# A change to a kernel

A Trainium2 kernel in raw Bass. Each change is traced through the code before it is run; then its result is given, and at the end why.

## The inputs

From the reference program:

~~~python
kernel_name = 'mk_xattn_ffn_d1_seqx_r4_9c85bd'
~~~

The reference program's inputs, by name, type and shape:

~~~text
x: float32 [8, 512, 256]
ctx_1024: float32 [8, 512, 256]
L0_xattn_Wq: float32 [256, 256]
L0_xattn_Wkv: float32 [256, 512]
L0_xattn_Wo: float32 [256, 256]
L0_xattn_rel_bias: float32 [32, 16]
L0_ffn_gate_weight: float32 [32, 256]
L0_ffn_e_score_correction_bias: float32 [32]
L0_ffn_experts_gate_up: float32 [32, 256, 256]
L0_ffn_experts_down: float32 [32, 256, 128]
L0_ffn_shared_gate_w: float32 [256, 256]
L0_ffn_shared_up_w: float32 [256, 256]
L0_ffn_shared_down_w: float32 [256, 256]
~~~

## The kernel

This version passes the check below. Parts that the changes do not touch are left out, as marked.

~~~python
import numpy as np
import concourse.bass as bass
import concourse.mybir as mybir
from contextlib import ExitStack
F32 = mybir.dt.float32
BF16 = mybir.dt.bfloat16
I32 = mybir.dt.int32
U32 = mybir.dt.uint32
ALU = mybir.AluOpType
ACT = mybir.ActivationFunctionType
X = mybir.AxisListType.X
P = 128
B, S, E = 8, 512, 256
H, D = 16, 16
TB = S // P
EC = E // P
# ... lines 17 to 32 left out
NE, TOPK, NG, TOPG, SCALE = 32, 6, 8, 4, 2.5
GS = NE // NG
FI, SI = 128, 256
REG = B * S + P
PADS = NE * REG
ROWW = E + 4
# ... lines 39 to 42 left out
    def __init__(self, sem, per=1, ahead=2):
        self.sem, self.per, self.ahead = sem, per, ahead
    def value(self, n, part=None):
        return (n + self.ahead) * self.per + (self.per if part is None else part)
def stand_alone(eng, passed):
    eng.sem_inc(passed, 1)
def build(nc, a, out):
    ctx = ExitStack()
    counts = []
    def sem(name):
        return ctx.enter_context(nc.semaphore(name))
    def count(name, per=1, ahead=2):
        c = Count(sem(name), per, ahead)
        counts.append(c)
        return c
    def dram(name, shape, dt):
        return nc.dram_tensor(name, shape, dt, kind="Internal").ap()
    with ctx:
        sc = dict(
# ... lines 62 to 67 left out
            x1=dram("x1", [B, P, TB, E], F32),
            base=dram("base", [B, P, TB, E], F32),
# ... lines 70 to 76 left out
        with ExitStack() as held:
            ident = held.enter_context(nc.sbuf_tensor("ident", [P, P], F32))
            identb = held.enter_context(nc.sbuf_tensor("identb", [P, P], BF16))
            with nc.sbuf_tensor("near", [P, H, NEAR_W], F32) as near:
# ... lines 81 to 83 left out
            with nc.sbuf_tensor("tiles", [1, 2, 2 * P], I32) as tiles:
                with nc.sbuf_tensor("weights", [P, NE * WE], F32) as weights:
# ... lines 86 to 88 left out
def prepare(nc, a, sc, counts, sem, passed, ident, identb, near):
    loaded, dve, pe, act, far_out, far_in = (sem("prep_" + n) for n in ("loaded", "dve", "pe", "act", "out", "in"))
    with (
        nc.sbuf_tensor("rel", [H, BUCKETS], F32) as rel,
        nc.sbuf_tensor("relmax", [H, 1], F32) as relmax,
        nc.sbuf_tensor("relT", [BUCKETS, H], F32) as relT,
        nc.sbuf_tensor("oh_diag", [BUCKETS, DIAG], F32) as oh_diag,
        nc.sbuf_tensor("oh_far", [BUCKETS, TB * S], F32) as oh_far,
        nc.sbuf_tensor("ediag", [H, DIAG], F32) as ediag,
        nc.sbuf_tensor("krows32", [KS - ROW_MAX, S], F32) as krows32,
        nc.sbuf_tensor("krows16", [KS - ROW_MAX, S], BF16) as krows16,
        nc.sbuf_tensor("fparts", [H, 3, TB * S], BF16) as fparts,
        nc.sbuf_tensor("frest", [H, 2, TB * S], F32) as frest,
        nc.psum_tensor("pt", [BUCKETS, H], F32) as pt,
        nc.psum_tensor("pd", [H, 512], F32) as pd,
        nc.psum_tensor("pf", [H, TB * S], F32) as pf,
# ... lines 105 to 160 left out
def project_counts(count, sem):
    return dict(
        weights=sem("pr_weights"), ones=sem("pr_ones"),
        x_in=[count(f"pr_x_in{u}", 16) for u in range(2)], c_in=[count(f"pr_c_in{u}", 16) for u in range(2)],
        parts_out=[count(f"pr_parts_out{u}", 16) for u in range(2)], v_out=[count(f"pr_v_out{u}", 16) for u in range(2)],
        stats=count("pr_stats", 8), rstd=count("pr_rstd", 2), xn=count("pr_xn", TB),
        tp=count("pr_tp", 2), xnT=count("pr_xnT", 2), mm=count("pr_mm", 4), part1=count("pr_part1", 4),
# ... lines 168 to 170 left out
def project(nc, a, sc, c, passed, ident):
    def pair(name, shape, dt=F32):
        return [es.enter_context(nc.sbuf_tensor(f"pr_{name}{u}", shape, dt)) for u in range(2)]
    with ExitStack() as es:
# ... lines 175 to 177 left out
        x, xn, xnT, cT = pair("x", [P, TB, E]), pair("xn", [P, TB, E]), pair("xnT", [P, EC, S]), pair("cT", [P, EC, S])
        st, mv, var, rstd = pair("st", [P, TB, 6]), pair("mv", [P, TB, 2]), pair("var", [P, TB]), pair("rstd", [P, TB])
        parts, vt, rest = pair("parts", [P, 4, 3, S], BF16), pair("vt", [P, TB, H, VW]), pair("rest", [P, S])
        tp = [es.enter_context(nc.psum_tensor(f"pr_tp{i}", [P, S], F32)) for i in range(EC)]
# ... lines 182 to 188 left out
        def _(sp):
            sp.dma_start(wq[:, :, :], a["wq"].rearrange("(c p) e -> p c e", p=P)).then_inc(c["weights"], 16)
            sp.dma_start(wkv[:, :, :], a["wkv"].rearrange("(c p) e -> p c e", p=P)).then_inc(c["weights"], 16)
            def load(n, u, it):
                sp.dma_start(x[u][:, :, :], x_rows[n]).then_inc(c["x_in"][u].sem, 16)
                sp.dma_start(cT[u][:, :, :], cT_cols[n]).then_inc(c["c_in"][u].sem, 16)
            def body(n, u, first, last, it):
                if first:
                    load(n, u, it)
                sp.wait_ge(c["part3"].sem, c["part3"].value(n))
                sp.dma_start(parts_d[bass.ds(n, 1)].rearrange("o p w s -> (o p) w s"),
                             parts[u][:, :, :, :].rearrange("p w t s -> p w (t s)")).then_inc(c["parts_out"][u].sem, 16)
                sp.wait_ge(c["v"].sem, c["v"].value(n))
                sp.dma_start(sc["v"][bass.ds(n, 1)].rearrange("o p k h w -> (o p) (k h w)"),
                             vt[u][:, :, :, :].rearrange("p k h w -> p (k h w)")).then_inc(c["v_out"][u].sem, 16)
            load(0, 0, 0)
            load(1, 1, 0)
            def step(n, u, it, last):
                body(n, u, False, last, it)
                if not last:
                    sp.wait_ge(c["xn"].sem, c["xn"].value(n))
                    sp.dma_start(x[u][:, :, :], x_rows[bass.ds(n + 2, 1)].rearrange("o p t e -> (o p) t e")).then_inc(c["x_in"][u].sem, 16)
                    sp.dma_start(cT[u][:, :, :], cT_cols[bass.ds(n + 2, 1)].rearrange("o p c s -> (o p) c s")).then_inc(c["c_in"][u].sem, 16)
# ... lines 212 to 227 left out
            def body(n, u):
                g.wait_ge(c["stats"].sem, c["stats"].value(n))
                stand_alone(g, passed)
                g.tensor_scalar(var[u][:, :], mv[u][:, :, 1], EPS, None, ALU.add).then_inc(c["rstd"].sem, 1)
                g.wait_ge(c["rstd"].sem, c["rstd"].value(n, 1))
                g.tensor_tensor(rstd[u][:, :], var[u][:, :], half[:, :], ALU.pow).then_inc(c["rstd"].sem, 1)
# ... lines 234 to 237 left out
        def _(v):
            def stats(n, u, it):
                v.wait_ge(c["x_in"][u].sem, c["x_in"][u].value(it))
                v.wait_ge(c["rstd"].sem, c["rstd"].value(n - 2))
                v.wait_ge(c["xn"].sem, c["xn"].value(n - 2))
# ... lines 243 to 248 left out
            def normalise(n, u):
                v.wait_ge(c["rstd"].sem, c["rstd"].value(n))
                v.wait_ge(c["tp"].sem, c["tp"].value(n - 2))
                for t in range(TB):
                    v.tensor_scalar(xn[u][:, t, :], x[u][:, t, :], mv[u][:, t, 0:1], rstd[u][:, t:t + 1],
                                    ALU.subtract, ALU.mult).then_inc(c["xn"].sem, 1)
# ... lines 255 to 267 left out
            def body(n, u, it, last):
                if not last:
                    stats(n + 1, 1 - u, it + u)
                split(n, u, it)
                if not last:
                    normalise(n + 1, 1 - u)
# ... lines 274 to 282 left out
                    s.wait_ge(c["tp"].sem, c["tp"].value(n, i + 1))
                    s.wait_ge(c["mm"].sem, c["mm"].value(n - 2, 2))
                    s.copy(xnT[u][:, i, :], tp[i][:, :]).then_inc(c["xnT"].sem, 1)
            def body(n, u, it, last):
                s.wait_ge(c["parts_out"][u].sem, c["parts_out"][u].value(it - 1))
                for w in range(4 + 1):
                    if w < 4:
                        s.wait_ge(c["mm"].sem, c["mm"].value(n, w + 1))
                        s.copy(parts[u][:, w, 0, :], qk[w][:, :]).then_inc(c["part1"].sem, 1)
                    if w >= 1:
                        s.wait_ge(c["rest"].sem, c["rest"].value(n, w))
                        s.copy(parts[u][:, w - 1, 1, :], rest[(w - 1) % 2][:, :]).then_inc(c["part2"].sem, 1)
                if not last:
                    xnT_out(n + 1, 1 - u)
                s.wait_ge(c["v_out"][u].sem, c["v_out"][u].value(it - 1))
                for i in range(2):
                    s.wait_ge(c["vmm"].sem, c["vmm"].value(n, i + 1))
                    s.copy(vt[u][:, 2 * i:2 * i + 2, :, 0:D],
                           vp[i][:, :, :].rearrange("p k (h d) -> p k h d", h=H)).then_inc(c["v"].sem, 1)
# ... lines 302 to 312 left out
                    t_.wait_ge(c["xn"].sem, c["xn"].value(n))
# ... lines 314 to 316 left out
                    last.then_inc(c["tp"].sem, 1)
# ... lines 318 to 370 left out
def attend(nc, a, sc, c, passed, ident, identb, near):
    with ExitStack() as es:
        def sb(name, shape, dt=F32):
            return es.enter_context(nc.sbuf_tensor("at_" + name, shape, dt))
        def ps(name, shape, dt=F32):
            return es.enter_context(nc.psum_tensor("at_" + name, shape, dt))
# ... lines 377 to 384 left out
        res, x1 = sb("res", [P, TB, E]), sb("x1", [P, TB, E])
# ... lines 386 to 398 left out
        def _(sp):
            sp.dma_start(wo[:, :, :], a["wo"].rearrange("(c p) e -> p c e", p=P)).then_inc(c["once"], 16)
            for u in range(2):
                sp.dma_start(ks[ROW_MAX:KS, u, :, :], sc["krows"].rearrange("r (o s) -> r o s", o=1).to_broadcast([KS - ROW_MAX, H, S])).then_inc(c["rows"], 16)
                sp.dma_start(qs[ROW_FAR:KS, u, :, :], sc["far"].rearrange("p k h s -> (p k) h s")).then_inc(c["rows"], 16)
# ... lines 404 to 408 left out
            def maxima(n, i):
# ... lines 410 to 413 left out
                sp.dma_start(qs[ROW_MAX:ROW_FAR, put(n), H // 2 * i:H // 2 * (i + 1), :].rearrange("t o h s -> t (o h s)"),
                             sc["negmax"][bass.ds(n, 1), :, NH2 * i:NH2 * (i + 1)].rearrange("o t c q -> (o t) (c q)")).then_inc(c["nm_in"][i].sem, 16)
            def v_group(n, g):
                sp.dma_start(vt[:, :, 4 * g:4 * g + 4, :].rearrange("p k h w -> p k (h w)"),
                             sc["v"][bass.ds(n, 1), :, :, 4 * g:4 * g + 4, :].rearrange("o p k h w -> (o p) k (h w)")).then_inc(c["v_in"][g].sem, 16)
            def store(n):
                sp.wait_ge(c["x1"].sem, c["x1"].value(n))
                sp.dma_start(sc["x1"][bass.ds(n, 1)].rearrange("o p t e -> (o p) t e"), x1[:, :, :]).then_inc(c["x1_out"].sem, 16)
            def residual(n):
                sp.wait_ge(c["x1"].sem, c["x1"].value(n - 1))
                sp.dma_start(res[:, :, :], x_rows[bass.ds(n, 1)].rearrange("o p t e -> (o p) t e")).then_inc(c["res"].sem, 16)
# ... lines 425 to 452 left out
        def _(v):
# ... lines 454 to 471 left out
            def normalise(n, g):
                v.wait_ge(c["op"].sem, c["op"].value(n, g + 1))
                heads = mp[:, :, :].rearrange("p t (h w) -> p t h w", w=VW)
                v.wait_ge(c["on"].sem, c["on"].value(n, g))
                v.reciprocal(rc[:, :, :], heads[:, :, :, D]).then_inc(c["rc"].sem, 1)
                v.wait_ge(c["rc"].sem, c["rc"].value(n, g + 1))
                v.wait_ge(c["onp"].sem, c["onp"].value(n - 1))
                v.tensor_tensor(on[:, :, 4 * g * D:4 * (g + 1) * D].rearrange("p t (h d) -> p t h d", d=D), heads[:, :, :, 0:D],
                                rc[:, :, :].rearrange("p t (h o) -> p t h o", o=1).to_broadcast([P, TB, 4, D]), ALU.mult).then_inc(c["on"].sem, 1)
            def add_residual(n, i):
# ... lines 482 to 485 left out
                v.tensor_add(x1[:, 2 * i:2 * i + 2, :], mp[:, :, :].rearrange("p a b -> p (a b)").rearrange("p (t e) -> p t e", e=E),
                             res[:, 2 * i:2 * i + 2, :]).then_inc(c["x1"].sem, 1)
# ... lines 488 to 513 left out
        def _(s):
# ... lines 515 to 518 left out
            def o_out(n, g):
                s.wait_ge(c["pv"].sem, c["pv"].value(n, 4 * g + 4))
                s.wait_ge(c["op"].sem, c["op"].value(n, g - 1))
                s.copy(o_sb[g % 2][:, :], op[:, :]).then_inc(c["o"].sem, 1)
            def onT_out(n, i):
                s.wait_ge(c["onp"].sem, c["onp"].value(n, i + 1))
                s.wait_ge(c["wo"].sem, c["wo"].value(n - 1))
                s.copy(onT[:, i, :], mp[:, :, :].rearrange("p a b -> p (a b)")).then_inc(c["onT"].sem, 1)
            def nmT_out(n, i):
                s.wait_ge(c["nmp"].sem, c["nmp"].value(n, i + 1))
                s.wait_ge(c["nm_out"][i].sem, c["nm_out"][i].value(n - 1))
                s.copy(nmT[:, i, :, :].rearrange("c t q -> c (t q)"), mpb[0:NH2, 0:3 * P]).then_inc(c["nmT"].sem, 1)
# ... lines 531 to 553 left out
        def _(g_):
            def batch(n):
                for k in range(CH):
# ... lines 557 to 560 left out
                    g_.tensor_tensor(pr[k % 4][:, :, lo:hi], pr[k % 4][:, :, lo:hi], near[:, h:h + 2, at:at + hi - lo],
                                     ALU.mult).then_inc(c["mul"].sem, 1)
# ... lines 563 to 565 left out
        def _(t):
# ... lines 567 to 611 left out
            def project_out(n, i):
                if i == 0:
                    t.wait_ge(c["onT"].sem, c["onT"].value(n))
                else:
                    t.wait_ge(c["x1"].sem, c["x1"].value(n, 1))
# ... lines 617 to 629 left out
            def batch(n, first, last):
                for k in range(CH):
# ... lines 632 to 653 left out
                    if k in AT_O:
                        g = AT_O.index(k)
                        def read():
                            if g == 0:
                                t.wait_ge(c["x1"].sem, c["x1"].value(n - 1))
# ... lines 659 to 666 left out
            t.wait_ge(c["rows"], 64)
# ... lines 668 to 672 left out
            with t.Fori(1, B - 1) as n:
# ... lines 674 to 676 left out
            o_back(B - 1, 3, lambda: t.wait_ge(c["on"].sem, c["on"].value(B - 1, 3)))
            for i in range(EC):
                on_back(B - 1, i)
            for i in range(2):
                project_out(B - 1, i)
def route_counts(count, sem):
# ... lines 683 to 694 stand in the diff
    with ExitStack() as es:
        def sb(name, shape, dt=F32):
            return es.enter_context(nc.sbuf_tensor("rt_" + name, shape, dt))
        def pair(name, shape, dt=F32):
            return [sb(f"{name}{u}", shape, dt) for u in range(2)]
        def ps(name, shape, dt=F32):
            return es.enter_context(nc.psum_tensor("rt_" + name, shape, dt))
        gate, wsh, wsd = sb("gate", [P, EC, NE]), sb("wsh", [P, EC, 2 * SI]), sb("wsd", [P, SI // P, E])
# ... lines 703 to 709 stand in the diff
        ex, sig, sfc = sb("ex", [P, TB, NE]), sb("sig", [P, TB, NE]), sb("sfc", [P, TB, NE])
        gmax, gcmp, geq, rank = sb("gmax", [P, TB, NG]), sb("gcmp", [P, TB, NG, NG]), sb("geq", [P, TB, NG, NG]), sb("rank", [P, TB, NG])
        cand, left, top = sb("cand", [P, TB, NE + 8]), sb("left", [P, TB, NE + 8]), sb("top", [P, TB, 8])
        sel, selb, wgt = sb("sel", [P, TB, NE]), sb("selb", [P, TB, NE], BF16), sb("wgt", [P, TB, NE])
        wsum, winv = sb("wsum", [P, TB]), sb("winv", [P, TB])
        cnt, key, ktop = sb("cnt", [P, TB + 1, NE]), sb("key", [P, TB, NE]), sb("ktop", [P, TB, 8])
        hit, dst = sb("hit", [P, TB, TOPK, NE]), sb("dst", [P, TB, TOPK], I32)
        sg, h, hT = pair("sg", [P, SI]), pair("h", [P, SI]), pair("hT", [P, SI // P, P])
        padrow, padidx = sb("padrow", [P, ROWW]), sb("padidx", [P, NE], U32)
        ends, starts, ntile = sb("ends", [P, NE]), sb("starts", [P, NE]), sb("ntile", [P, NE])
        nti, zero = sb("nti", [P, NE], I32), sb("zero", [P, NE])
        index, ind, ind2 = sb("index", [P, 2]), sb("ind", [P, 2, NE]), sb("ind2", [P, 2, NE])
        num, start, tab_i = sb("num", [P, 2]), sb("start", [P, 2]), sb("tab_i", [P, 2, 2], I32)
        tp = [ps(f"tp{i}", [P, S]) for i in range(EC)]
        lp = ps("l", [P, 4, TB, NE])
        up = [ps(f"up{i}", [P, 2, SI]) for i in range(2)]
# ... lines 726 to 731 stand in the diff
                              (ebias, a["ebias"].to_broadcast([P, NE])), (earlier, a["earlier"].rearrange("p (i j) -> p i j", j=NG)),
                              (regions, a["regions"]), (before32, a["before"])):
# ... lines 734 to 754 stand in the diff
            sp.dma_start(sc["tiletab"].rearrange("w p c -> p w c"), tab_i[:, :, :]).then_inc(c["tab"], 16)
            sp.wait_ge(c["tab"], 16)
            sp.dma_start(tiles[:, :, :], sc["tiletab"].rearrange("w p c -> (w p c)").rearrange("(o w i) -> o w i", o=1, w=2)).then_inc(c["tiles"], 16)
            sp.wait_ge(c["padrow"], 1)
            sp.dma_start(sc["slots"][PADS:PADS + P, :], padrow[:, :]).then_inc(c["dummy"], 16)
            sp.wait_ge(c["tiles"], 16)
            sp.wait_ge(c["dummy"], 16)
        @block.gpsimd
        def _(g):
# ... lines 764 to 769 left out
            for u in range(2):
                g.memset(rows[u][:, :, :, :], 0.0).then_inc(init, 1)
            g.memset(padrow[:, :], 0.0).then_inc(init, 1)
            g.iota(dst[:, :, :], [[P, TB], [B * S, TOPK]], base=0, channel_multiplier=1).then_inc(init, 1)
            g.iota(index[:, :], [[1, 2]], base=0, channel_multiplier=2, allow_small_or_imprecise_dtypes=True).then_inc(init, 1)
            g.wait_ge(init, 10)
            g.memset(padrow[:, E + 1:E + 2].bitcast(I32), 1 << 20).then_inc(c["padrow"], 1)
            def norm(n, u):
                g.wait_ge(c["stats"].sem, c["stats"].value(n))
                stand_alone(g, passed)
# ... lines 780 to 800 stand in the diff
                g.indirect_dma_start(sc["slots"], bass.IndirectOffsetOnAxis(ap=padidx[:, e:e + 1], axis=0),
                                     padrow[:, :], None).then_inc(c["pads"], 16)
            for u in range(2):
                g.wait_ge(c["scat"][u].sem, c["scat"][u].value(B // 2 - 1))
            g.wait_ge(c["pads"], 16 * NE)
        @block.vector
        def _(v):
            def scattered(u, it):
                if not isinstance(it, int) or it:
                    v.wait_ge(c["scat"][u].sem, c["scat"][u].value(it - 1))
            def stats(n, u, it):
                v.wait_ge(c["x_in"][u].sem, c["x_in"][u].value(it))
                v.wait_ge(c["xn"].sem, c["xn"].value(n - 2))
                for t in range(TB):
                    v.bn_stats(st[u][:, t, :], x[u][:, t, :]).then_inc(c["stats"].sem, 1)
                v.wait_ge(c["stats"].sem, c["stats"].value(n, TB))
# ... lines 817 to 832 stand in the diff
                    if len(ops) == TB:
                        stand_alone(v, passed)
# ... lines 835 to 840 stand in the diff
                last1 = lambda ap: ap.rearrange("p t (g o) -> p t g o", o=1)
                step(lambda: v.tensor_scalar(sig[:, :, :], ex[:, :, :], 1.0, None, ALU.add))
                step(lambda: v.reciprocal(sig[:, :, :], sig[:, :, :]))
                step(lambda: v.tensor_tensor(sfc[:, :, :], sig[:, :, :],
                                             ebias[:, :].rearrange("p (o e) -> p o e", o=1).to_broadcast([P, TB, NE]), ALU.add))
                step(lambda: v.tensor_reduce(gmax[:, :, :], groups(sfc[:, :, :]), X, ALU.max))
                gi = last1(gmax[:, :, :]).to_broadcast([P, TB, NG, NG])
                gj = gmax[:, :, :].rearrange("p t (o g) -> p t o g", o=1).to_broadcast([P, TB, NG, NG])
# ... lines 849 to 873 left out
                step(lambda: v.tensor_tensor(key[:, :, :], lp[:, 1, :, :], cnt[:, 0:TB, :], ALU.add))
                step(lambda: v.scalar_tensor_tensor(key[:, :, :], key[:, :, :], 1.0,
                                                    regions[:, :].rearrange("p (o e) -> p o e", o=1).to_broadcast([P, TB, NE]), ALU.add, ALU.add))
                step(lambda: v.tensor_tensor(key[:, :, :], key[:, :, :], sel[:, :, :], ALU.mult))
                step(*[lambda t=t: v.max(ktop[:, t, :], key[:, t, :]) for t in range(TB)])
                scattered(u, it)
                step(lambda: v.tensor_scalar(slots[u][:, :, :], ktop[:, :, 0:TOPK], -1.0, None, ALU.add),
                     lambda: v.tensor_tensor(hit[:, :, :, :], key[:, :, :].rearrange("p t (o e) -> p t o e", o=1).to_broadcast([P, TB, TOPK, NE]),
                                             last1(ktop[:, :, 0:TOPK]).to_broadcast([P, TB, TOPK, NE]), ALU.is_equal),
                     lambda: v.tensor_copy(rows[u][:, :, :, E + 1].bitcast(I32), dst[:, :, :]))
                step(lambda: v.tensor_tensor(hit[:, :, :, :], hit[:, :, :, :],
# ... lines 885 to 920 stand in the diff
            done = [0]
            def step(op):
                if done[0]:
                    v.wait_ge(end, done[0])
                op().then_inc(end, 1)
                done[0] += 1
            v.tensor_scalar(num[:, :], index[:, :], 0.5, None, ALU.mult).then_inc(c["init"], 1)
            v.wait_ge(c["init"], 12)
            step(lambda: v.scalar_tensor_tensor(padidx[:, :], last, num[:, 0:1], regions[:, :], ALU.add, ALU.add))
            step(lambda: v.tensor_scalar(nti[:, :], last, float(P - 1), None, ALU.add))
# ... lines 931 to 938 left out
            step(lambda: v.tensor_reduce(start[:, :], ind2[:, :, :], X, ALU.add))
            step(lambda: v.tensor_scalar(tab_i[:, 1, :], num[:, :], float(NE - 1), float(WE), ALU.min, ALU.mult))
            step(lambda: v.tensor_sub(start[:, :], index[:, :], start[:, :]))
            step(lambda: v.tensor_scalar(start[:, :], start[:, :], float(P), None, ALU.mult))
            step(lambda: v.scalar_tensor_tensor(start[:, :], num[:, :], float(REG), start[:, :], ALU.mult, ALU.add))
            step(lambda: v.tensor_scalar(tab_i[:, 0, :], start[:, :], float(PADS), None, ALU.min))
            assert done[0] == T_LAST
        @block.scalar
        def _(s):
            def xT_out(n, u):
                for i in range(EC):
# ... lines 950 to 976 stand in the diff
                t_.wait_ge(c["xn"].sem, c["xn"].value(n))
# ... lines 978 to 988 stand in the diff
                last.then_inc(c["lg"].sem, 1)
            def shared_up(n, u, t):
                t_.wait_ge(c["h"].sem, c["h"].value(n, t - 1))
                for i in range(EC):
                    last = t_.matmul(up[t % 2][:, :, :].rearrange("p a b -> p (a b)"), xT[u][:, i, t * P:(t + 1) * P], wsh[:, i, :],
                                     start=(i == 0), stop=(i == EC - 1))
                last.then_inc(c["up"].sem, 1)
            def hidden_back(n, t):
                t_.wait_ge(c["h"].sem, c["h"].value(n, t + 1))
                t_.wait_ge(c["hT"].sem, c["hT"].value(n, t))
                for i in range(SI // P):
                    last = t_.transpose(hp[:, i, :], h[t % 2][:, i * P:(i + 1) * P], ident[:, :])
                last.then_inc(c["ht"].sem, 1)
            def shared_down(n, t):
                t_.wait_ge(c["hT"].sem, c["hT"].value(n, t + 1))
                t_.wait_ge(c["base"].sem, c["base"].value(n, t - 1))
                for i in range(SI // P):
                    last = t_.matmul(dp[t % 2][:, 0:E], hT[t % 2][:, i, :], wsd[:, i, :], start=(i == 0), stop=(i == SI // P - 1))
                last.then_inc(c["dn"].sem, 1)
            def counts(n):
                t_.wait_ge(c["r"].sem, c["r"].value(n, R_SELECTED))
# ... lines 1010 to 1038 stand in the diff
def expert_counts(count, sem):
    def each(name, per=1, ahead=2, ring=2):
        return [count(f"ex_{name}{u}", per, ahead) for u in range(ring)]
    return dict(
        weights=sem("ex_weights"), x_in=each("x_in", 16, ring=XR), y_out=each("y_out", 16, 0, YR),
        tp=each("tp"), xT=each("xT"), up=each("up"), silu=each("silu"), h=each("h"),
        ht=each("ht"), hT=each("hT"), dn=each("dn"), y=each("y"),
    )
def experts(nc, a, sc, c, passed, ident, tiles, weights):
    with ExitStack() as es:
        def ring(k, name, shape, dt=F32):
            return [es.enter_context(nc.sbuf_tensor(f"ex_{name}{u}", shape, dt)) for u in range(k)]
        def banks(name):
            return [es.enter_context(nc.psum_tensor(f"ex_{name}{u}", [P, 512], F32)) for u in range(2)]
        x, xT = ring(XR, "x", [P, ROWW]), ring(2, "xT", [P, EC, P])
        sg, h, hT, y = ring(2, "sg", [P, FI]), ring(2, "h", [P, FI]), ring(2, "hT", [FI, P]), ring(YR, "y", [P, E])
        tp, up, hp, dp = banks("tp"), banks("up"), banks("hp"), banks("dp")
# ... lines 1056 to 1058 left out
        def step(name, v):
            return c[name][v % len(c[name])]
        def fixed(it):
            return lambda name, v: step(name, v).value((U * it + v) // len(c[name]))
        def loop(eng, body, peel=1):
            for n in range(peel * U):
                body(n % U, n // U, fixed(n // U), n < U, False)
            with eng.Fori(peel, TILES // U - 1) as it:
                held = {}
                def at(name, v):
                    k, ring = step(name, v), len(c[name])
                    key = (k.per, k.ahead, ring, v // ring)
                    if key not in held:
                        held[key] = eng.snap(k.value(it * (U // ring) + v // ring))
                    return held[key]
                for u in range(U):
                    body(u, it, at, False, False)
            for u in range(U):
                body(u, TILES // U - 1, fixed(TILES // U - 1), False, True)
# ... lines 1078 to 1080 left out
        def _(sp):
            def load(n, u):
                sp.dma_start(x[u][:, :], sc["slots"][bass.ds(entry(sp, 0, n, PADS), P), :]).then_inc(c["x_in"][u].sem, 16)
            for u in range(U):
                load(u, u)
            def body(u, it, at, first, last):
                if not last:
                    sp.wait_ge(step("y_out", u).sem, at("y_out", u))
                    load(it * U + (U + u), u)
# ... lines 1090 to 1092 left out
            def body(u, it, at, first, last):
                g.wait_ge(step("y", u).sem, at("y", u))
                stand_alone(g, passed)
                g.indirect_dma_start(sc["y"], bass.IndirectOffsetOnAxis(ap=x[u][:, E + 1:E + 2].bitcast(U32), axis=0),
                                     y[u % YR][:, :], None, bounds_check=NY - 1, oob_is_err=False).then_inc(step("y_out", u).sem, 16)
# ... lines 1098 to 1101 left out
        def _(s):
            def hT_out(v, at, first):
                s.wait_ge(step("ht", v).sem, at("ht", v))
                if not (first and v < 2):
                    s.wait_ge(step("dn", v - 2).sem, at("dn", v - 2))
                s.copy(hT[v % 2][:, :], hp[v % 2][:, 0:P]).then_inc(step("hT", v).sem, 1)
            def xT_out(v, at):
                s.wait_ge(step("tp", v).sem, at("tp", v))
                s.copy(xT[v % 2][:, :, :], tp_[v % 2]).then_inc(step("xT", v).sem, 1)
            def body(u, it, at, first, last):
                s.wait_ge(step("up", u).sem, at("up", u))
                s.activation(sg[u % 2][:, :], up_[u % 2][:, 0, :], ACT.Silu).then_inc(step("silu", u).sem, 1)
                if not (last and u >= U - 2):
                    xT_out(u + 2, at)
                if u or not first:
                    hT_out(u - 1, at, first)
# ... lines 1118 to 1122 left out
        def _(v):
            def weigh(w, at, used):
                v.wait_ge(step("dn", w).sem, at("dn", w))
                if used:
                    v.wait_ge(step("y_out", w).sem, at("y_out", w - YR))
                v.tensor_scalar(y[w % YR][:, :], dp[w % 2][:, 0:E], x[w % U][:, E:E + 1], None, ALU.mult).then_inc(step("y", w).sem, 1)
            def body(u, it, at, first, last):
                w = u - 2
                v.wait_ge(step("silu", u).sem, at("silu", u))
                v.tensor_tensor(h[u % 2][:, :], sg[u % 2][:, :], up_[u % 2][:, 1, :], ALU.mult).then_inc(step("h", u).sem, 1)
                if w >= 0 or not first:
                    weigh(w, at, not first or w >= YR)
# ... lines 1135 to 1138 left out
        def _(t):
            def x_back(v, at):
                t.wait_ge(step("x_in", v).sem, at("x_in", v))
                for i in range(EC):
                    last = t.transpose(tp_[v % 2][:, i, :], x[v % U][:, i * P:(i + 1) * P], ident[:, :])
                last.then_inc(step("tp", v).sem, 1)
            def weights_of(n):
                return entry(t, 1, n, (NE - 1) * WE)
            def down(v, at, w, first):
                t.wait_ge(step("hT", v).sem, at("hT", v))
                if not (first and v < 2):
                    t.wait_ge(step("y", v - 2).sem, at("y", v - 2))
                t.matmul(dp[v % 2][:, 0:E], hT[v % 2][:, :], weights[:, bass.ds(w + EC * 2 * FI, E)],
                         start=True, stop=True).then_inc(step("dn", v).sem, 1)
            held = {}
            def h_back(v, at):
                t.wait_ge(step("h", v).sem, at("h", v))
                t.transpose(hp[v % 2][:, 0:P], h[v % 2][:, :], ident[:, :]).then_inc(step("ht", v).sem, 1)
            def body(u, it, at, first, last):
                if u == 0 and not first:
                    for d in (-2, -1):
                        held[d] = weights_of(it * U + d)
                held[u] = weights_of(it * U + u)
                t.wait_ge(step("xT", u).sem, at("xT", u))
                for i in range(EC):
                    mm = t.matmul(up[u % 2][:, 0:2 * FI], xT[u % 2][:, i, :],
                                  weights[:, bass.ds(held[u] + i * 2 * FI, 2 * FI)], start=(i == 0), stop=(i == EC - 1))
                mm.then_inc(step("up", u).sem, 1)
                if not (last and u >= U - 2):
                    x_back(u + 2, at)
                if u or not first:
                    h_back(u - 1, at)
                if u >= 2 or not first:
                    down(u - 2, at, held[u - 2], first)
# ... lines 1173 to 1180 left out
def combine_counts(count, sem):
    return dict(b_in=[count(f"co_b_in{u}", 16) for u in range(4)], y_in=[count(f"co_y_in{u}", 16) for u in range(4)],
                out=[count(f"co_out{u}", 16) for u in range(4)],
                add=count("co_add", TOPK), addp=count("co_addp", TOPK))
def combine(nc, a, sc, c, out):
    U = 4
    with ExitStack() as es:
# ... lines 1188 to 1195 left out
        def _(sp):
            def load(it, u):
                sp.dma_start(acc[u][:, :], sc["base"][bass.ds(it, 1), :, u, :].rearrange("o p e -> (o p) e")).then_inc(c["b_in"][u].sem, 16)
                sp.dma_start(y[u][:, :, :], y_rows[bass.ds(it * TB + u, 1)].rearrange("o p j e -> (o p) j e")).then_inc(c["y_in"][u].sem, 16)
# ... lines 1200 to 1206 left out
        def _(s):
            with s.Fori(0, B) as it:
                for u in range(U):
                    k = sum_sem(u)
                    s.wait_ge(k.sem, k.value(it * 2 + u // 2))
                    s.dma_start(out_rows[bass.ds(it * TB + u, 1)].rearrange("o p e -> (o p) e"), acc[u][:, :]).then_inc(c["out"][u].sem, 16)
            for u in range(U):
                s.wait_ge(c["out"][u].sem, c["out"][u].value(B - 1))
        def sums(eng, k, odd):
            with eng.Fori(0, B) as it:
                for half in range(2):
                    u, m = 2 * half + odd, it * 2 + half
                    eng.wait_ge(c["b_in"][u].sem, c["b_in"][u].value(it))
                    eng.wait_ge(c["y_in"][u].sem, c["y_in"][u].value(it))
                    for j in range(TOPK):
                        if j:
                            eng.wait_ge(k.sem, k.value(m, j))
                        eng.tensor_tensor(acc[u][:, :], acc[u][:, :], y[u][:, j, :], ALU.add).then_inc(k.sem, 1)
# ... lines 1225 to 1243 left out
        before=np.triu(np.ones((P, P), np.float32), 1),
        earlier=np.broadcast_to((g[None, :] < g[:, None]).astype(np.float32).reshape(1, -1), (P, NG * NG)).copy(),
        regions=np.broadcast_to(np.arange(NE, dtype=np.float32)[None, :] * REG, (P, NE)).copy(),
    )
def arrays_of(i):
# ... lines 1249 to 1251 left out
    shared = np.concatenate([n("L0_ffn_shared_gate_w"), n("L0_ffn_shared_up_w")])
    return dict(
# ... lines 1254 to 1259 left out
        shared=t(shared.reshape(2 * SI, EC, P).transpose(2, 1, 0)),
# ... lines 1261 to 1273 left out
~~~

## The check

Each version is built for the chip and then run in the instruction-level simulator with its race detector on. The run must end, and the outputs must be finite and agree with the reference within bounds. A version can fail by a data race, a semaphore race, a deadlock, NaN or inf, wrong values, a read of memory that it has not written, or a refusal by the build. The simulator fills memory that was never written with NaN and refuses most reads of bytes that still belong to an earlier tile. The race detector takes semaphore waits and drains, with what follows from them, as order. Queue order serves between TensorE's matmuls and transposes, except in the row-tile case below; on another engine it does not order a compute instruction's write after an earlier compute instruction's read, whatever the distance. It also counts as data races, when nothing orders them, two engines on one PSUM bank and 32-partition quadrant, reads included; two matmuls from different row tiles of one tiling mode into one bank and quadrant; and two Pool instructions in which different Q7 cores both read or both write the same 16 partitions, the cores being counted from each operand's start partition. A wait on an engine's compute instruction covers its earlier compute instructions. Most reads of SBUF or PSUM bytes last written under another tensor's name are refused, padding included.

## Change 1, to the kernel above

~~~diff
--- before.py
+++ after.py
@@ -683,12 +683,12 @@
     return dict(
         once=sem("rt_once"), init=sem("rt_init"), end=sem("rt_end"), pads=sem("rt_pads"), padrow=sem("rt_padrow"),
         tab=sem("rt_tab"), tiles=sem("rt_tiles"), dummy=sem("rt_dummy"),
-        x_in=[count(f"rt_x_in{u}", 16) for u in range(2)], base_out=[count(f"rt_base_out{u}", 16) for u in range(2)],
+        x_in=[count(f"rt_x_in{u}", 16) for u in range(2)], base_in=[count(f"rt_base_in{u}", 16) for u in range(2)], base_out=[count(f"rt_base_out{u}", 16) for u in range(2)],
         scat=[count(f"rt_scat{u}", 16 * TB * TOPK, 0) for u in range(2)],
         stats=count("rt_stats", 8), rstd=count("rt_rstd", 2), xn=count("rt_xn", TB), tp=count("rt_tp", 2),
         xT=count("rt_xT", 2), lg=count("rt_lg"), ex=count("rt_ex"), r=count("rt_r", R_STEPS),
         cnt=count("rt_cnt"), up=count("rt_up", TB), silu=count("rt_silu", TB), h=count("rt_h", TB),
-        ht=count("rt_ht", TB), hT=count("rt_hT", TB), dn=count("rt_dn", TB), base=count("rt_base", TB),
+        ht=count("rt_ht", TB), hT=count("rt_hT", TB), dn=count("rt_dn", TB), base=count("rt_base", TB), rows=count("rt_rows", TB),
     )
 R_STEPS = 46
 def route(nc, a, sc, c, passed, ident, tiles, weights, weights_in):
@@ -703,7 +703,7 @@
         ebias, earlier, regions = sb("ebias", [P, NE]), sb("earlier", [P, NG, NG]), sb("regions", [P, NE])
         before, ones = sb("before", [P, P], BF16), sb("ones", [P, P], BF16)
         before32, half = sb("before32", [P, P]), sb("half", [P, TB])
-        x, rows, xT = pair("x", [P, TB, E]), pair("rows", [P, TB, TOPK, ROWW]), pair("xT", [P, EC, S])
+        x, xn, rows, xT = pair("x", [P, TB, E]), pair("xn", [P, TB, E]), pair("rows", [P, TB, TOPK, ROWW]), pair("xT", [P, EC, S])
         st, mv, var, rstd = pair("st", [P, TB, 6]), pair("mv", [P, TB, 2]), pair("var", [P, TB]), pair("rstd", [P, TB])
         base = pair("base", [P, TB, E])
         slots = pair("slots", [P, TB, TOPK], U32)
@@ -726,6 +726,14 @@
         hp = ps("h", [P, 2 * SI // P, P])
         dp = [ps(f"d{i}", [P, 2 * E]) for i in range(2)]
         block = es.enter_context(nc.Block())
+        def loop(eng, body):
+            for u in range(2):
+                body(u, u, 0, u == 0, False)
+            with eng.Fori(1, B // 2 - 1) as it:
+                for u in range(2):
+                    body(it * 2 + u, u, it, False, False)
+            for u in range(2):
+                body(B - 2 + u, u, B // 2 - 1, False, True)
         @block.sync
         def _(sp):
             for dst_, src in ((gate, a["gateT"].rearrange("(c p) e -> p c e", p=P)), (wsh, a["shared"]), (wsd, a["shared_dn"]),
@@ -734,21 +742,27 @@
                 sp.dma_start(dst_[tuple(slice(None) for _ in dst_.shape)], src).then_inc(c["once"], 16)
             def load(n, u):
                 sp.dma_start(x[u][:, :, :], sc["x1"][bass.ds(n, 1)].rearrange("o p t e -> (o p) t e")).then_inc(c["x_in"][u].sem, 16)
-            def step(n, u, last):
+            def load_base(n, u):
+                sp.dma_start(base[u][:, :, :], sc["x1"][bass.ds(n, 1)].rearrange("o p t e -> (o p) t e")).then_inc(c["base_in"][u].sem, 16)
+            def store_base(n, u, it):
                 sp.wait_ge(c["base"].sem, c["base"].value(n))
                 sp.dma_start(sc["base"][bass.ds(n, 1)].rearrange("o p t e -> (o p) t e"), base[u][:, :, :]).then_inc(c["base_out"][u].sem, 16)
+            def body(n, u, it, first, last):
                 if not last:
                     sp.wait_ge(c["xn"].sem, c["xn"].value(n))
                     load(n + 2, u)
-            load(0, 0)
-            load(1, 1)
+                if not first:
+                    store_base(n - 1, 1 - u, it + u - 1)
+                    sp.wait_ge(c["base_out"][1 - u].sem, c["base_out"][1 - u].value(it + u - 1))
+                    if not (last and u):
+                        load_base(n + 1, 1 - u)
+            for u in range(2):
+                load(u, u)
+                load_base(u, u)
             for e in range(0, NE, 4):
                 sp.dma_start(weights[:, e * WE:(e + 4) * WE], a["experts"][:, e * WE:(e + 4) * WE]).then_inc(weights_in, 16)
-            with sp.Fori(0, B // 2 - 1) as it:
-                for u in range(2):
-                    step(it * 2 + u, u, False)
-            for u in range(2):
-                step(B - 2 + u, u, True)
+            loop(sp, body)
+            store_base(B - 1, 1, B // 2 - 1)
             for u in range(2):
                 sp.wait_ge(c["base_out"][u].sem, c["base_out"][u].value(B // 2 - 1))
             sp.wait_ge(c["end"], T_LAST)
@@ -780,21 +794,19 @@
                 g.tensor_scalar(var[u][:, :], mv[u][:, :, 1], EPS, None, ALU.add).then_inc(c["rstd"].sem, 1)
                 g.wait_ge(c["rstd"].sem, c["rstd"].value(n, 1))
                 g.tensor_tensor(rstd[u][:, :], var[u][:, :], half[:, :], ALU.pow).then_inc(c["rstd"].sem, 1)
-            def body(n, u, last):
-                if not last:
-                    norm(n + 1, 1 - u)
+            def body(n, u, it, first, last):
                 g.wait_ge(c["r"].sem, c["r"].value(n))
+                g.wait_ge(c["rows"].sem, c["rows"].value(n))
                 stand_alone(g, passed)
                 for t in range(TB):
                     for j in range(TOPK):
                         g.indirect_dma_start(sc["slots"], bass.IndirectOffsetOnAxis(ap=slots[u][:, t, j:j + 1], axis=0),
                                              rows[u][:, t, j, :], None).then_inc(c["scat"][u].sem, 16)
+                    if t == 0 and not last:
+                        norm(n + 2, u)
             norm(0, 0)
-            with g.Fori(0, B // 2 - 1) as it:
-                for u in range(2):
-                    body(it * 2 + u, u, False)
-            body(B - 2, 0, False)
-            body(B - 1, 1, True)
+            norm(1, 1)
+            loop(g, body)
             g.wait_ge(c["end"], 1)
             g.wait_ge(c["padrow"], 1)
             for e in range(NE):
@@ -817,16 +829,25 @@
                 stand_alone(v, passed)
                 for t in range(TB):
                     v.bn_aggr(mv[u][:, t, :], st[u][:, t, :]).then_inc(c["stats"].sem, 1)
-            def normalise(n, u, it):
+            def normalise(n, u):
                 v.wait_ge(c["rstd"].sem, c["rstd"].value(n))
-                scattered(u, it)
+                v.wait_ge(c["rows"].sem, c["rows"].value(n - 2))
                 v.wait_ge(c["tp"].sem, c["tp"].value(n - 2))
                 for t in range(TB):
-                    v.tensor_scalar(rows[u][:, t, :, 0:E], x[u][:, t:t + 1, :].to_broadcast([P, TOPK, E]), mv[u][:, t, 0:1],
+                    v.tensor_scalar(xn[u][:, t, :], x[u][:, t, :], mv[u][:, t, 0:1],
                                     rstd[u][:, t:t + 1], ALU.subtract, ALU.mult).then_inc(c["xn"].sem, 1)
-            def choose(n, u, it):
+            def gate_hidden(n, t):
+                v.wait_ge(c["silu"].sem, c["silu"].value(n, t + 1))
+                v.wait_ge(c["ht"].sem, c["ht"].value(n, t - 1))
+                v.tensor_tensor(h[t % 2][:, :], sg[t % 2][:, :], up[t % 2][:, 1, :], ALU.mult).then_inc(c["h"].sem, 1)
+            def add_shared(n, u, it, t):
+                if t == 0:
+                    v.wait_ge(c["base_in"][u].sem, c["base_in"][u].value(it))
+                v.wait_ge(c["dn"].sem, c["dn"].value(n, t + 1))
+                v.tensor_tensor(base[u][:, t, :], dp[t % 2][:, 0:E], base[u][:, t, :], ALU.add).then_inc(c["base"].sem, 1)
+            def choose(n, u, it, between):
                 k = c["r"]
-                done = [0]
+                done, calls = [0], [0]
                 def step(*ops):
                     if done[0]:
                         v.wait_ge(k.sem, k.value(n, done[0]))
@@ -835,6 +856,8 @@
                     for op in ops:
                         op().then_inc(k.sem, 1)
                         done[0] += 1
+                    calls[0] += 1
+                    between.get(calls[0], lambda: None)()
                 v.wait_ge(k.sem, k.value(n - 1))
                 v.wait_ge(c["ex"].sem, c["ex"].value(n))
                 groups = lambda ap: ap.rearrange("p t (g s) -> p t g s", s=GS)
@@ -885,36 +908,29 @@
                                              wgt[:, :, :].rearrange("p t (o e) -> p t o e", o=1).to_broadcast([P, TB, TOPK, NE]), ALU.mult),
                      lambda: v.tensor_scalar(dst[:, :, :], dst[:, :, :], float(S), None, ALU.add))
                 step(lambda: v.tensor_reduce(rows[u][:, :, :, E], hit[:, :, :, :], X, ALU.add))
-                assert done[0] == R_STEPS, done
-            def shared(n, u, it):
-                v.wait_ge(c["base_out"][u].sem, c["base_out"][u].value(it - 1))
-                for t in range(TB + 1):
-                    if t < TB:
-                        v.wait_ge(c["silu"].sem, c["silu"].value(n, t + 1))
-                        v.wait_ge(c["ht"].sem, c["ht"].value(n, t - 1))
-                        v.tensor_tensor(h[t % 2][:, :], sg[t % 2][:, :], up[t % 2][:, 1, :], ALU.mult).then_inc(c["h"].sem, 1)
-                    if t:
-                        v.wait_ge(c["dn"].sem, c["dn"].value(n, t))
-                        v.tensor_tensor(base[u][:, t - 1, :], dp[(t - 1) % 2][:, 0:E], x[u][:, t - 1, :], ALU.add).then_inc(c["base"].sem, 1)
+                assert done[0] == R_STEPS and all(i <= calls[0] for i in between), (done, calls)
             v.wait_ge(c["init"], 10)
             v.wait_ge(c["once"], 7 * 16)
             v.tensor_copy(before[:, :], before32[:, :]).then_inc(c["init"], 1)
             stats(0, 0, 0)
-            normalise(0, 0, 0)
-            def body(n, u, it, last):
-                choose(n, u, it)
-                if not last:
+            normalise(0, 0)
+            def body(n, u, it, first, last):
+                between = {}
+                if not first:
+                    m = (n - 1, 1 - u, it + u - 1)
+                    for t in range(TB):
+                        between[HIDDEN_AT[t]] = lambda t=t: gate_hidden(m[0], t)
+                        between[SHARED_AT[t]] = lambda t=t: add_shared(*m, t)
+                if not (last and u):
                     stats(n + 1, 1 - u, it + u)
-                shared(n, u, it)
-                if not last:
-                    normalise(n + 1, 1 - u, it + u)
-            body(0, 0, 0, False)
-            body(1, 1, 0, False)
-            with v.Fori(1, B // 2 - 1) as it:
-                for u in range(2):
-                    body(it * 2 + u, u, it, False)
-            body(B - 2, 0, B // 2 - 1, False)
-            body(B - 1, 1, B // 2 - 1, True)
+                    between[XN_AT] = lambda: normalise(n + 1, 1 - u)
+                choose(n, u, it, between)
+            loop(v, body)
+            for t in range(TB + 1):
+                if t < TB:
+                    gate_hidden(B - 1, t)
+                if t:
+                    add_shared(B - 1, 1, B // 2 - 1, t - 1)
             end = c["end"]
             last = cnt[:, TB, :]
             v.wait_ge(c["r"].sem, c["r"].value(B - 1))
@@ -950,27 +966,35 @@
                     s.wait_ge(c["tp"].sem, c["tp"].value(n, i + 1))
                     s.wait_ge(c["up"].sem, c["up"].value(n - 2))
                     s.copy(xT[u][:, i, :], tp[i][:, :]).then_inc(c["xT"].sem, 1)
-            def body(n, u, last):
+            def copy_rows(n, u, it, t):
+                if t == 0 and not (isinstance(it, int) and it == 0):
+                    s.wait_ge(c["scat"][u].sem, c["scat"][u].value(it - 1))
+                if t == 0:
+                    s.wait_ge(c["xn"].sem, c["xn"].value(n))
+                s.copy(rows[u][:, t, :, 0:E], xn[u][:, t:t + 1, :].to_broadcast([P, TOPK, E])).then_inc(c["rows"].sem, 1)
+            def shared(n, t):
+                if t < TB:
+                    s.wait_ge(c["up"].sem, c["up"].value(n, t + 1))
+                    s.wait_ge(c["h"].sem, c["h"].value(n, t - 1))
+                    s.activation(sg[t % 2][:, :], up[t % 2][:, 0, :], ACT.Silu).then_inc(c["silu"].sem, 1)
+                if t:
+                    s.wait_ge(c["ht"].sem, c["ht"].value(n, t))
+                    s.wait_ge(c["dn"].sem, c["dn"].value(n, t - 2))
+                    s.copy(hT[(t - 1) % 2][:, :, :], hp[:, 0:SI // P, :]).then_inc(c["hT"].sem, 1)
+            def body(n, u, it, first, last):
                 s.wait_ge(c["lg"].sem, c["lg"].value(n))
-                s.wait_ge(c["r"].sem, c["r"].value(n - 1))
                 s.activation(ex[:, :, :], lp[:, 0, :, :], ACT.Exp, scale=-1.0).then_inc(c["ex"].sem, 1)
                 for t in range(TB + 1):
-                    if t < TB:
-                        s.wait_ge(c["up"].sem, c["up"].value(n, t + 1))
-                        s.wait_ge(c["h"].sem, c["h"].value(n, t - 1))
-                        s.activation(sg[t % 2][:, :], up[t % 2][:, 0, :], ACT.Silu).then_inc(c["silu"].sem, 1)
+                    if not first:
+                        shared(n - 1, t)
                     if t:
-                        s.wait_ge(c["ht"].sem, c["ht"].value(n, t))
-                        s.wait_ge(c["dn"].sem, c["dn"].value(n, t - 2))
-                        s.copy(hT[(t - 1) % 2][:, :, :], hp[:, 0:SI // P, :]).then_inc(c["hT"].sem, 1)
-                if not last:
+                        copy_rows(n, u, it, t - 1)
+                if not (last and u):
                     xT_out(n + 1, 1 - u)
             xT_out(0, 0)
-            with s.Fori(0, B // 2 - 1) as it:
-                for u in range(2):
-                    body(it * 2 + u, u, False)
-            body(B - 2, 0, False)
-            body(B - 1, 1, True)
+            loop(s, body)
+            for t in range(TB + 1):
+                shared(B - 1, t)
         @block.tensor
         def _(t_):
             def transposes(n, u):
@@ -978,11 +1002,11 @@
                 for i in range(EC):
                     t_.wait_ge(c["xT"].sem, c["xT"].value(n - 1, i + 1))
                     for t in range(TB):
-                        last = t_.transpose(tp[i][:, t * P:(t + 1) * P], rows[u][:, t, 0, i * P:(i + 1) * P], ident[:, :])
+                        last = t_.transpose(tp[i][:, t * P:(t + 1) * P], xn[u][:, t, i * P:(i + 1) * P], ident[:, :])
                     last.then_inc(c["tp"].sem, 1)
             def logits(n, u):
                 t_.wait_ge(c["xT"].sem, c["xT"].value(n))
-                t_.wait_ge(c["r"].sem, c["r"].value(n - 1))
+                t_.wait_ge(c["r"].sem, c["r"].value(n - 1, R_COUNTED))
                 for t in range(TB):
                     for i in range(EC):
                         last = t_.matmul(lp[:, 0, t, :], xT[u][:, i, t * P:(t + 1) * P], gate[:, i, :], start=(i == 0), stop=(i == EC - 1))
@@ -1010,29 +1034,37 @@
                 flat = selb[:, :, :].rearrange("p t e -> p (t e)")
                 t_.matmul(lp[:, 1, :, :].rearrange("p t e -> p (t e)"), before[:, :], flat, start=True, stop=True)
                 t_.matmul(lp[:, 2, :, :].rearrange("p t e -> p (t e)"), ones[:, :], flat, start=True, stop=True).then_inc(c["cnt"].sem, 1)
-            def body(n, u, last):
-                logits(n, u)
+            def body(n, u, it, first, last):
                 for t in range(TB):
-                    shared_up(n, u, t)
-                    if t == 0:
+                    if not first:
+                        shared_up(n - 1, 1 - u, t)
+                        if t:
+                            hidden_back(n - 1, t - 1)
+                            shared_down(n - 1, t - 1)
+                    if t == 2:
                         counts(n)
-                    else:
-                        hidden_back(n, t - 1)
-                        shared_down(n, t - 1)
-                hidden_back(n, TB - 1)
-                shared_down(n, TB - 1)
-                if not last:
+                if not first:
+                    hidden_back(n - 1, TB - 1)
+                    shared_down(n - 1, TB - 1)
+                if not (last and u):
                     transposes(n + 1, 1 - u)
+                    logits(n + 1, 1 - u)
             t_.wait_ge(c["once"], 7 * 16)
             t_.wait_ge(c["init"], 11)
             transposes(0, 0)
-            with t_.Fori(0, B // 2 - 1) as it:
-                for u in range(2):
-                    body(it * 2 + u, u, False)
-            body(B - 2, 0, False)
-            body(B - 1, 1, True)
+            logits(0, 0)
+            loop(t_, body)
+            for t in range(TB):
+                shared_up(B - 1, 1, t)
+                if t:
+                    hidden_back(B - 1, t - 1)
+                    shared_down(B - 1, t - 1)
+            hidden_back(B - 1, TB - 1)
+            shared_down(B - 1, TB - 1)
+R_SELECTED = 22
 T_LAST = 14
-R_SELECTED = 22
+R_COUNTED = 33
+HIDDEN_AT, SHARED_AT, XN_AT = [4, 9, 16, 24], [8, 14, 20, 28], 19
 XR = 16
 YR = 8
 WE = (EC * 2 * FI) + E
~~~

### Trace

1. Hunk by hunk.
 - `route_counts` gains `base_in` (16 per load, two sides) and `rows` (TB = 4 per batch).
 - SBUF gains the pair `xn`, [P, 4, 256] F32.
 - A common `loop` peels n = 0, 1 and n = 6, 7, with `Fori(1, 3)` between them.
 - Sync loads `base` from `x1` and stores it one batch late.
 - Pool scatters after `r` and `rows`, with `norm(n + 2, u)` inside the scatters.
 - Vector writes `xn`, and the shared expert's `gate_hidden` and `add_shared` of batch n-1 run between the steps of `choose(n)`.
 - Scalar copies `xn` into `rows`, and its wait on `r` of n-1 goes.
 - TensorE transposes `xn`, issues `logits(n + 1)` at the end of body n, and waits `R_COUNTED` = 33 instead of all 46. `HIDDEN_AT`, `SHARED_AT`, `XN_AT` are new.

2. Space, in bytes per partition.
 - Outside: ident 512, identb 256, tiles 2048, weights 32·768·4 = 98304; sum 101120.
 - gate, wsh, wsd 6400: 107520. Small constants 512 + 1040: 109072.
 - x 8192, xn 8192, rows 2·4·6·260·4 = 49920, xT 8192: 183568. st to rstd 320, base 8192, slots 192: 192272.
 - ex, sig, sfc 1536; gmax, rank, gcmp, geq 2304; cand, left, top 1408; sel, selb, wgt 1280; wsum, winv 32; cnt, key, ktop 1280; hit, dst 3168: 203280.
 - sg, h, hT 6144; padrow, padidx 1168; ends to zero 640; index, ind, ind2 520; num, start, tab_i 32: 211784.
 - The Trainium skill's SBUF page gives about 208 KiB usable, 212992. About 1200 bytes remain, enough for padding of the small tensors. PSUM is unchanged: tp 2, l 1, up 2, h 1, d 2, eight banks.

3. Does the `base` buffer race? In body n Sync waits `base` value(n-1), stores `base[1-u]`, waits `base_out` of that side, and only then `load_base(n + 1, 1 - u)`. `add_shared` waits `base_in[u]` value(it) at t = 0. First trip: n = 0 skips the store; n = 1 stores batch 0 with it + u - 1 = 0 and loads batch 2 on side 0. Last: n = 7 stores 6, loads nothing, and `store_base(B - 1, 1, B // 2 - 1)` closes it. In-place input and output in `add_shared` have the same pattern, one operand in PSUM. Ordered.

4. Can `x` be reloaded too soon? Its readers are now only stats and normalise. `load(n + 2, u)` follows `xn` value(n), and that wait covers stats, issued earlier on Vector.

5. `xn` and `rows`. `normalise(n)` waits `rows` value(n-2) and `tp` value(n-2), the two readers of `xn[u]`. `copy_rows` waits `scat` of it-1 and `xn` value(n). Columns 0:E come from Scalar, E and E+1 from Vector, so bytes are disjoint. Pool waits both `r` and `rows` before the scatters. The pad columns are zeroed by the init memset under the same name.

6. Does Pool block in `norm(n + 2, u)`? It waits stats(n + 2), issued by Vector in body n + 1 after `choose(n)`. `choose(n)` waits only `scat` of the batch two back, whose scatters were issued already. `x_in` for n + 2 needs `xn(n)`, done earlier. `var[u]` and `rstd[u]` are rewritten after stats(n + 2), which waits `xn` value(n), itself behind `rstd` value(n). No cycle.

7. Do the interleaved waits lock up? TensorE's `counts(n)` sits after `shared_down(n - 1, 1)`, which needs h parts 1 and 2 (calls 4 and 9) and `base` part 1 (call 8). Scalar's `shared(n - 1, t)` needs up, h, ht and dn in that same order. `normalise` at call 19 needs `rstd(n + 1)`, from stats issued before `choose(n)`. The exact call that waits `cnt` is in left-out lines; R_SELECTED is op 22, and nothing printed closes a cycle.

8. Now `lp`. `ps("l", [P, 4, TB, NE])` is 4·4·32·4 = 2048 bytes: one whole bank. `logits(n + 1)` writes `lp[:, 0, ...]`, Vector reads `lp[:, 1, ...]` and `lp[:, 2, ...]` in that same bank. The Trainium skill's PSUM page says a TensorE write and a VectorE read in one bank and quadrant collide even on different columns. So the wait must cover Vector's last read of `lp`. Does 33 cover it?

9. Count back from the assertion `done[0] == R_STEPS`, 46, over printed lines. `rows[..., E]` reduce: op 46. The step with `wgt` and `dst`: 44, 45. The step `slots`, `hit`, `rows ... E + 1`: 41 to 43. Four `v.max`: 37 to 40. `key` times `sel`: 36. `key` with `regions`: 35. `v.tensor_tensor(key[:, :, :], lp[:, 1, :, :], cnt[:, 0:TB, :], ALU.add)`: 34. Each op increments once. The read of `lp[:, 1]` is therefore op 34, and `c["r"].value(n - 1, R_COUNTED)` passes once op 33 has completed, exactly when op 34 may begin.

10. Does some other wait order `logits(n + 1)` after op 34? Candidates are `xT` value(n + 1), and TensorE's earlier waits in body n.
 - `xT` follows `tp`, then `xn(n + 1)`, issued after call 19. Op 34 is six calls before the last; the assertion needs at least 28 calls, so op 34 is call 22 or later. `xn` does not cover it.
 - From n = 1 on, `hidden_back(n - 1, 3)` waits h part 4, issued after call 24, which may cover op 34 if that is call 24 or earlier; the total number of calls is not printed.
 - At n = 0 `first` skips all shared work. TensorE does `counts(0)` (r ≥ part 22), `transposes(1, 1)`, then `logits(1, 1)`: `xT` of batch 1 and r part 33. Scalar's path to `xT` is `copy_rows(0)` and `tp` of batch 1; neither waits on a later Vector op.
 So on the first trip the matmuls into `lp[:, 0]` and op 34's read of `lp[:, 1]` have no order between them, both released by the same count.

11. Rest, briefly. Scalar's `ex` rewrite follows `lg`, hence r part 33 of the previous batch, past the printed read in op 1. `xT_out(n + 1)` waits `up` value(n-1), the last reader of that side. `hp`, `sg`, `h`, `hT` keep their pairs of waits.

12. Weighing: space, `base`, `x`, `xn`, `rows` and the interleaving hold on the printed lines. `R_COUNTED` = 33 is one short of the op that reads `lp[:, 1]`, and on n = 0 no other edge replaces it. The forecast is a PSUM bank race between TensorE's `logits(1)` and Vector's `key` add, unordered on every schedule.

Verdict before the run: it fails with a data race (chance of passing: 5 in 100).

### Result

The version failed with a data race.

~~~text
PsumBankConflict: PSUM bank conflict (core 0): PE WRITE(rt_l) and the earlier DVE READ(rt_l) both use PSUM bank 2, partitions 0-31, and nothing orders them: the earlier instruction is DVE instruction #901 and engine PE is only synchronized with DVE instructions through #900.
Prior Instruction I-5792 : DVE TensorTensor wait:S[rt_r]>=125 out=[dt.float32@rt_key_set:[[128, 128], [1, 128]]] in=[dt.float32@rt_l_set+128:[[512, 128], [1, 128]], dt.float32@rt_cnt_set:[[160, 128], [1, 128]]] op=AluOpType.add  update:S[rt_r]++1
Current Instruction I-7009 :  PE Matmult wait:S[rt_r]>=125 out=[dt.float32@rt_l_set:[[512, 128], [1, 32]]] in=[dt.float32@rt_gate_set:[[64, 128], [1, 32]], dt.float32@rt_xT1_set:[[1024, 128], [1, 128]]] start_tensor_calc=True stop_tensor_calc=False tile_size=(128, 128) tile_position=(0, 0) 
~~~

## Trying a fix

Step 9 found it. DVE #901 is op 34, the `key` add reading `lp[:, 1]`; both it and the PE matmul wait `rt_r` >= (0 + 2) * 46 + 33 = 125. PE is synchronized through #900 only. `R_COUNTED = 33` must include that read: 34, or 126.

~~~diff
--- before.py
+++ after.py
@@ -1064,5 +1064,5 @@
 R_SELECTED = 22
 T_LAST = 14
-R_COUNTED = 33
+R_COUNTED = 34
 HIDDEN_AT, SHARED_AT, XN_AT = [4, 9, 16, 24], [8, 14, 20, 28], 19
 XR = 16
~~~

With 34, `logits(1)` waits for 126, which only the `key` add's completion supplies. Printed ops 35 to 46 never read `lp`. No cycle appears: `counts(n)` precedes `logits(n + 1)` on TensorE, and `shared_down(n - 1, 3)` precedes it too, so Vector can reach op 34. No count or space total changes. The remaining risk is a second fault hidden by this early stop, perhaps in the interleaving with left-out steps; the printed waits show none. Chance of passing: 91 in 100.

The patched version passed the check.

The run confirms that a wait including op 34 closes the reported race, and that the checker finds no second fault; it was in the simulator, not on a chip. The patch cures the fault. It gives up only the overlap of `logits(n + 1)` with the `key` add, which the shared bank forbids; the rest of the change stays. No other printed wait uses `R_COUNTED`.

## Why change 1 failed

The rule comes from the checker and the Trainium skill's PSUM page: two engines may not use one PSUM bank and quadrant unordered, even on different columns. Before the change, `c["r"].value(n - 1)` waited for all 46 ops and so covered every read of `lp`.

By that page a chip is harmed whenever the two accesses overlap: `PSUM_COLLISION` and, mostly, wrong data in the read. No chip run shows how often.

The trace in hindsight. Steps 8 to 10 decided it; the count to op 34 and the missing edge on batch 0 both hold.

Step 7 is false in "`base` part 1 (call 8)": `shared_down(n - 1, 1)` waits `c["base"].value(n, t - 1)` with t = 1, so part 0, the earlier batches only. Its conclusion stands.

Step 6 is false in "`choose(n)` waits only `scat`": it also waits `ex` and `r`, and through `between` the shared expert's counts, `rows` and `tp` of n - 1, and `rstd` of n + 1, which Pool issues in body n - 1 or, for n = 0, before the loop. Pool's body n waits `r` of n before its `norm(n + 2, u)`, so `choose(n)` is done by then and no cycle follows.

Step 8's read of `lp[:, 2, ...]` and step 7's place of the `cnt` wait rested on left-out lines. The patched version, with only `R_COUNTED` altered, settles for the checker the doubts about space, deadlock and `ex`.

To carry over. When a wait on a step counter is loosened from the full count to a part, number the steps and check that the part includes the completion of the last access that conflicts with what the wait releases, or that another wait orders it. In PSUM, an access by another engine to the same bank and quadrant conflicts, other columns included. Check the peeled first trip separately, since waits skipped there cannot supply the order.
